# A change to a kernel

A Trainium2 kernel in raw Bass. Each change is traced through the code before it is run; then its result is given, and at the end why.

## The inputs

The reference program's inputs, by name, type and shape:

~~~text
x: float32 [4, 1024, 256]
ctx_768: float32 [4, 77, 192]
mask_BxS2_bk0: bool [4, 77]
g_xattn: float32 [2]
g_ffn: float32 [2]
L0_xattn_ln_x_g: float32 [192]
L0_xattn_ln_x_b: float32 [192]
L0_xattn_ln_l_g: float32 [256]
L0_xattn_ln_l_b: float32 [256]
L0_xattn_qn_g: float32 [64]
L0_xattn_kn_g: float32 [64]
L0_xattn_Wq: float32 [256, 256]
L0_xattn_Wkv: float32 [512, 192]
L0_xattn_Wlkv: float32 [512, 256]
L0_xattn_Wo: float32 [256, 256]
L0_xattn_bo: float32 [256]
L0_ffn_Wr: float32 [256, 64]
L0_ffn_br: float32 [64]
L0_ffn_Wup: float32 [64, 256, 64]
L0_ffn_bup: float32 [64, 64]
L0_ffn_Wgate: float32 [64, 256, 64]
L0_ffn_bgate: float32 [64, 64]
L0_ffn_Wdown: float32 [64, 64, 256]
L0_ffn_bdown: float32 [64, 256]
L1_xattn_Wq: float32 [256, 1024]
L1_xattn_Wk: float32 [192, 1024]
L1_xattn_Wv: float32 [192, 1024]
L1_xattn_Wo: float32 [1024, 256]
L1_xattn_bo: float32 [256]
L1_ffn_clip_x: float32 [1]
L1_ffn_clip_down: float32 [1]
L1_ffn_w_gate: float32 [704, 256]
L1_ffn_w_up: float32 [704, 256]
L1_ffn_w_down: float32 [256, 704]
~~~

## The kernel

This version passes the check below. Parts that the changes do not touch are left out, as marked.

~~~python
from contextlib import ExitStack
import concourse.bass as bass
from concourse import mybir
ALU = mybir.AluOpType
ACT = mybir.ActivationFunctionType
F32 = mybir.dt.float32
F16 = mybir.dt.float16
BF16 = mybir.dt.bfloat16
U32 = mybir.dt.uint32
U8 = mybir.dt.uint8
X = mybir.AxisListType.X
EPS = 1e-5
# ... lines 13 to 18 left out
    def wait_ge(self, name, value):
        if value > self.passed.get(name, 0):
            self.e.wait_ge(self.sems[name], value)
            self.passed[name] = value
# ... lines 23 to 67 left out
def build(nc, I, out):
    ctx = ExitStack()
    with ctx:
        emit(nc, I, out, ctx)
def emit(nc, I, out, ctx):
    S = Counted(nc, ctx)
# ... lines 74 to 79 left out
    xv = I["x"].rearrange("(i p) d -> p i d", p=128)
# ... lines 81 to 83 left out
    def bank(i, n=1):
        return ps[:, i, :] if n == 1 else ps[:, i:i + n, :].rearrange("p b n -> p (b n)")
# ... lines 86 to 90 left out
    L = area(BASE, WORDS)
# ... lines 92 to 102 left out
    KAc, KBc, KM = L.take([4, 4, 77], F16), L.take([4, 4, 77], F16), L.take([4, 77], F16)
# ... lines 104 to 120 left out
    MX, MC = L.take([4, 8]), L.take([4, 8])
    RD = [L.take([4]) for _ in range(2)]
    SETS = []
    for _ in range(2):
        at = L.at
        KQ = [L.take([4, 1024], F16) for _ in range(4)] + [[L.take([8, 4, 65], F16) for _ in range(2)]]
        SETS.insert(0, (at, L.at, KQ))
    assert SETS[0][0] <= WORDS - 8192
    R = area(SETS[0][0], SETS[0][1])
    WL, WC, WO = R.take([2, 768]), R.take([2, 512]), R.take([2, 256])
    U = area(SETS[1][0], SETS[1][1])
    WA, WB, TT = U.take([8, 256]), U.take([2, 1024]), U.take([8, 308])
    cT = U.take([2, 308])
    s0_ = U.at
    SM = [[U.take([4, 308], F16) for _ in range(2)] for _ in range(2)]
    U = area(s0_, SETS[1][1])
    SV = [[U.take([4, 256], F16) for _ in range(2)] for _ in range(2)]
    UF = [area(SETS[1][1] - 308 * (z + 1), SETS[1][1]).take([308]) for z in range(2)]
    assert s0_ + 4 * 616 <= SETS[1][1] - 616
    R = area(q0_, q0_ + 4096)
# ... lines 141 to 145 left out
    T_ = area(TOP, WORDS)
    stg, SC, B1, B2 = T_.take([4096]), T_.take([2048]), T_.take([2048]), T_.take([2048])
    FS_at = T_.at
    SCt, SCt2 = [v.rearrange("p (j h e) -> p j h e", h=2, e=64) for v in (SC, T_.take([2048]))]
# ... lines 150 to 165 left out
    STG = [stg[:, 1024 * i:1024 * i + 1024] for i in range(4)]
# ... lines 167 to 173 left out
    L = area(BASE, TOP)
# ... lines 175 to 180 left out
    PT = [[L.take([10, 128], F16) for _ in range(2)] for _ in range(3)]
# ... lines 182 to 187 left out
    K_ = area(TOP + 5024, WORDS)
    XH = [K_.take([4, 256]) for _ in range(6)] + [Z.take([4, 256]) for _ in range(2)]
    raw = area(TOP + 5024 + 2048, WORDS)
    wg, wu, wd = raw.take([6, 256]), raw.take([6, 256]), raw.take([2, 704])
    L = area(AFTER, TOP)
    WG, WU, WDq = L.take([2, 704], BF16), L.take([2, 704], BF16), L.take([6, 256], BF16)
    sw, s, am, rw = L.take([16]), L.take([24]), L.take([32]), L.take([16])
    H = area(BASE, H_end).take([6, 4096])
    L = area(TOP, TOP + 5024)
    XQ = [L.take([2, 512], BF16) for _ in range(2)]
    FSb = [L.take([512]) for _ in range(2)]
    Y2 = [L.take([4, 256]) for _ in range(2)]
    mg, nmg = L.take([1]), L.take([1])
    SD, dg = L.take([256]), L.take([128])
    hm, sgx = L.take([48]), L.take([12])
    HQ = [area(v, v + 1536).take([6, 512], BF16) for v in HQ_at]
# ... lines 204 to 227 stand in the diff
            n = 72 * b + t
            o += [(n, "SC", b, t), (n + 1.1, "LO", b, t), (n + LAG + 0.9, "GA", b, t)]
        for tg in range(2):
            p = 72 * b + 36 * tg + 35 + LAG + 1
            o += [(p + 1.6, "PA", b, tg, 0), (p + 3.6, "PB", b, tg, 0), (p + 5.6, "PA", b, tg, 1), (p + 7.6, "PB", b, tg, 1)]
        return o
    def routing():
        o = [(0, "RW")]
        for n in range(8):
            p = 216 + (2 + 6.5 * n if n < 6 else 54 if n == 6 else 90)
            o += [(p, "RA", n), (p + 2.5, "RB", n), (p + 4, "RT", n, 0), (p + 4.5, "RT", n, 1), (p + 6, "RC", n), (p + 8, "RD", n)]
        o += [(216 + 32, "SP", 0)]
        ex = [(lv, k) for lv in range(10) for k in range(lv + 1)]
        o += [(216 + 33.5 + 1.5 * n, "SX", 0) + x for n, x in enumerate(ex[:SORT_EARLY])]
        o[0] = (215.5, "RW")
        return [(x[0] + 0.4,) + x[1:] for x in o]
# ... lines 244 to 251 left out
        tg, r = divmod(t, 36)
# ... lines 253 to 255 left out
    for c in range(4):
        for nm, D in (("Wup", UP), ("Wgate", GT)):
            for k in range(2):
                W1JOBS.append((I[nm][128 * k:128 * k + 128, 1024 * c:1024 * c + 1024],
                               D[0][:, k, 1024 * c:1024 * c + 1024], D[1][:, k, 1024 * c:1024 * c + 1024]))
    for c2 in range(8):
        W1JOBS.append((I["Wdown"][512 * c2:512 * c2 + 512, :].rearrange("(c p) d -> p c d", p=128),
# ... lines 263 to 275 left out
    PTL = PT
# ... lines 277 to 306 left out
    for n, (g, c, early) in enumerate(UNITS):
# ... lines 308 to 310 left out
    for src in range(2):
        SIDE += [("round", src, c) for c in (0, 2, 4)]
        SIDE += [("flip", src, k, c0) for k in range(2) for c0 in (0, 4)]
# ... lines 314 to 342 left out
    def tensor(e):
        W = Lane(e, S, "pe_own")
        empty = {b: [] for b in range(8)}
        def claim(*banks):
            for b in banks:
                for name, n in empty[b]:
# ... lines 349 to 358 left out
        for k in range(2):
            mm(bank(0)[:, 0:512], rep(lb[:, k:k + 1], [128, 128]), WL[:, k, 0:512], k == 0, k == 1)
            m = mm(bank(1)[:, 0:256], rep(lb[:, k:k + 1], [128, 128]), WL[:, k, 512:768], k == 0, k == 1)
        m.then_inc(S["first"], 1)
        empty[0] = empty[1] = [("bias", 1)]
        W.wait_ge("const", 5)
        def C0():
# ... lines 366 to 369 left out
            empty[6] = [("bias", 2)]
        def C2():
# ... lines 372 to 376 left out
            empty[4], empty[5] = [("cact", 1), ("ctl", 1)], [("cact", 2), ("ctl", 2)]
        def C3(b):
            bk = 6 + b % 2
            claim(bk)
            W.wait_ge("cact", 2)
            W.wait_ge("ctl", 2)
            W.wait_ge("wsplit", 2)
            for k, n in ((0, 128), (1, 64)):
                m = mm3(bank(bk)[0:77, :], (CTh[0:n, k, b, :], CTl[0:n, k, b, :]), (WCh[0:n, k, :], WCl[0:n, k, :]),
                        k == 0, k == 1)
            m.then_inc(S["first"], 1)
            empty[bk] = [("ckv", 2 * b + 2)]
        def C5(b):
            bk = 4 + b % 2
            claim(bk)
            W.wait_ge("kcn", b + 1)
            for h in range(4):
                m = tp(bank(bk)[:, 77 * h:77 * h + 77], KC[0:77, b, h, :], ident[0:77, 0:77])
            m.then_inc(S["first"], 1)
            empty[bk] = [("cact", 6 + b + 1), ("ctl", 2 + b + 1)]
# ... lines 397 to 403 stand in the diff
            empty[bk] = [("t1e", 8 * ph + c + 1)]
        def PU(i):
            if i < 32:
                h = 4 * (i // 4 % 4) + i % 4
# ... lines 408 to 425 stand in the diff
                W.wait_ge("xn", 4 * n + t + 1)
                m = tp(bank(bk)[:, 128 * t:128 * t + 128], src[:, t, 128 * k:128 * k + 128], ident)
            m.then_inc(S["xT"], 1)
            empty[bk] = [("xTh", 2 * n + k + 1), ("xTl", 2 * n + k + 1)]
        def TU(b, tg, k):
            turned(xh, k, k, 2 * b + tg)
        def PJ(b, tg, t):
            g = 2 * b + tg
            bk = 2 * (t % 2)
            claim(bk, bk + 1)
            W.wait_ge("xTh", 2 * g + 2)
            W.wait_ge("xTl", 2 * g + 2)
            W.wait_ge("wsplit", 1)
            for k in range(2):
                L_ = (XTh[:, k, 128 * t:128 * t + 128], XTl[:, k, 128 * t:128 * t + 128])
                mm3(bank(bk), L_, (WLh[:, k, 0:512], WLl[:, k, 0:512]), k == 0, k == 1)
                m = mm3(bank(bk + 1)[:, 0:256], L_, (WLh[:, k, 512:768], WLl[:, k, 512:768]), k == 0, k == 1)
            m.then_inc(S["pj"], 1)
            empty[bk] = empty[bk + 1] = [("qkv", 2 * (4 * g + t + 1))]
        def TR(b, tg, k):
# ... lines 446 to 452 left out
            m.then_inc(S["tr"], 1)
            empty[bk] = [("qa" if w else "ka", 4 * g + h + 1), ("ql" if w else "kb", 4 * g + h + 1)]
        def MXT_(b, h, j):
            KA, KB, QA, QB, V = SETS[b % 2][2]
# ... lines 457 to 461 left out
            if j == 2:
                W.wait_ge("km", 4 * b + h + 1)
                for i in range(8):
                    m = mm(bank(bk + i // 4)[:, 77 * (i % 4):77 * (i % 4) + 77], QA[0:64, h, 128 * i:128 * i + 128],
                           KM[0:64, h, :], True, True)
# ... lines 467 to 471 left out
            empty[bk] = empty[bk + 1] = [("mxr", m_ + 1)]
        def QBT(b, h):
# ... lines 474 to 480 left out
            empty[bk] = [("qm", 4 * b + h + 1)]
        def SCO(b, t):
            n = 72 * b + t
            _, tg, h, c = steps(n)
            KA, KB, QA, QB, V = SETS[b % 2][2]
# ... lines 486 to 496 left out
            mm(bank(bk)[0:nk_], lb_, QB[0:65, h, q0:q0 + 512], False, True).then_inc(S["sc"], 1)
            empty[bk] = [("p", n + 1)]
        def GA(b, t_):
            n = 72 * b + t_
            _, tg, h, c = steps(n)
            V = SETS[b % 2][2][4]
            sl, bk = n % 8, 6 + h % 2
            nk_ = 128 if c < 8 else 77
            v = [x[:, c, h, :] for x in V] if c < 8 else [VCh[0:77, b, h, :], VCl[0:77, b, h, :]]
            if c == 0:
                claim(bk)
                W.wait_ge("vh", 8 * b + 8)
# ... lines 509 to 522 left out
            empty[bk] = [("o", 8 * b + 4 * tg + h + 1)]
        def PA(b, tg, j):
# ... lines 525 to 531 left out
            empty[7] = [("oth", 2 * g + j + 1), ("otl", 2 * g + j + 1)]
        def PB(b, tg, j):
# ... lines 534 to 540 left out
            empty[7] = [("x1", 4 * g + 2 * j + 1)]
        def RT(g, k):
            turned(xh, k, k, 8 + g)
        def RC(g):
# ... lines 545 to 554 left out
            empty[2 + z] = [("rls", 2 * g + 1)]
        def SPT(p):
            for q in range(2):
# ... lines 558 to 562 left out
                empty[q] = [("fb", 2 * p + q + 1)]
        do = {"C0": C0, "C2": C2, "C3": C3, "C5": C5, "PT": PT, "PU": PU, "PV": PV, "TU": TU, "PJ": PJ, "TR": TR, "MX": MXT_,
              "QB": QBT, "SC": SCO, "GA": GA, "PA": PA, "PB": PB, "RT": RT, "RC": RC, "SP": SPT}
        for x in ORDER:
            if x[0] in do:
                do[x[0]](*x[1:])
# ... lines 569 to 577 left out
        def early(n, gate):
# ... lines 579 to 582 left out
            if gate:
                wide(GT, n, g, c, 6 + n % 2, "gt")
                empty[6 + n % 2] = [("gev", n + 1)]
            else:
                wide(UP, n, g, c, 4 + n % 2, "up")
                empty[4 + n % 2] = [("sil", n + 1)]
        def count(s_):
            T_ = 2 if s_ == 0 else 8
# ... lines 591 to 593 left out
        def rank_equal():
# ... lines 595 to 600 left out
            empty[2] = [("routed", 4)]
# ... lines 602 to 606 left out
        def shares(q):
# ... lines 608 to 613 left out
            empty[q % 2] = [("fD", q + 1)]
        def share(q):
            W.wait_ge("fD", q + 1)
            for h in range(2):
# ... lines 618 to 622 left out
                empty[bk] = [("fsc", 2 * q + h + 1), ("fl", 2 * q + h + 1)]
        SPT(1)
        for q in range(4):
# ... lines 626 to 631 left out
            empty[bk] = [("sS", q + 1)]
# ... lines 633 to 648 left out
        def widen(w, turned_before):
# ... lines 650 to 657 left out
            empty[w % 2] = [("sil", w + 1)]
        def narrow(n):
# ... lines 660 to 677 left out
            if c == 31:
                empty[b0], empty[b0 + 1] = [("my", DONE[g] + 1)], [("my", DONE[g] + 2)]
        just_turned, wide_last = False, EARLY - 1
        for x in EXPERTS:
            if x[0] == "widen":
                n, wide_last = x[1:]
                widen(wide_last, just_turned)
                empty[2 + wide_last % 2] = [("hf", 2 * n + 1)]
# ... lines 686 to 691 left out
        def sim(i):
# ... lines 693 to 697 left out
            for n, (n0, n1) in enumerate(SL):
# ... lines 699 to 702 left out
                empty[n] = [("sf", 3 * i + n + 1)]
            m.then_inc(S["sim"], 1)
        def gather1(j):
            b, T_ = j // 8, PTL[j % 3]
            claim(6)
            W.wait_ge("ph", 3 * j + 3)
# ... lines 709 to 714 left out
            empty[6] = [("y1", j + 1)]
        def flip(j):
            W.wait_ge("pn", j + 1)
            for n, c0 in enumerate((0, 4, 8)):
                claim(3 + n)
                for c in range(c0, min(c0 + 4, 10)):
                    r_ = 128 if c < 9 else 80
                    m = tp(bank(3 + n)[0:r_, 128 * (c - c0):128 * (c - c0) + 128], LP[j % 3][:, 128 * c:128 * c + r_], ident)
                m.then_inc(S["pf"], 1)
                empty[3 + n] = [("ph", 3 * j + n + 1), ("pl", 3 * j + n + 1)]
        def side(x):
            if x[0] == "flip":
                src, k, c0 = x[1:]
                claim(7)
                W.wait_ge("wq", 6 * src + 6)
                for c in range(c0, 4 if c0 == 0 else 6):
                    r_ = 128 if c < 5 else 64
                    m = tp(bank(7)[:, 128 * (c - c0):128 * (c - c0) + r_], (wg, wu)[src][0:r_, c, 128 * k:128 * k + 128],
                           ident[0:r_, 0:r_])
                m.then_inc(S["wt"], 1)
                empty[7] = [("wc", 4 * src + 2 * k + c0 // 4 + 1)]
            elif x[0] == "flipd":
# ... lines 737 to 744 left out
                empty[7] = [("wc", 9 + x[1] // 2)]
# ... lines 746 to 756 left out
        def whole_max(n):
# ... lines 758 to 762 left out
            empty[7] = [("wmd", 3 * n + 3)]
        def whole(g):
            W.wait_ge("xq", g + 1)
            for k in range(2):
# ... lines 767 to 770 left out
                empty[6 + k] = [("xqe", 2 * g + k + 1)]
# ... lines 772 to 774 left out
        for n in range(48):
# ... lines 776 to 783 left out
            empty[n % 3], empty[3 + n % 3] = [("fsl", n + 1)], [("fh", n + 1)]
# ... lines 785 to 791 left out
        for g in range(8):
# ... lines 793 to 802 left out
            empty[b0] = empty[b0 + 1] = [("y2", g + 1)]
    def vector(e):
        W = Lane(e, S, "dve_own")
        def tt(o, a, b, op):
            return e.tensor_tensor(o, a, b, op)
# ... lines 808 to 828 left out
        def normed(dst, g, done="xn"):
            for i in range(4 * g, 4 * g + 4):
                ts(dst[:, i % 4, :], xs[:, i, :], mv[:, i, 0:1], rst[:, i:i + 1], ALU.subtract,
                   ALU.mult).then_inc(S[done], 1)
        def turned_lo(XTh_, XTl_, k, bk, n):
            W.wait_ge("xTh", 2 * n + k + 1)
            tt(XTl_[:, k, :], bank(bk), XTh_[:, k, :], ALU.subtract).then_inc(S["xTl"], 1)
        def WLT():
# ... lines 837 to 839 left out
            for k in range(2):
                m = ts(WL[:, k, :], WL[:, k, :], lg[:, k:k + 1], None, ALU.mult)
            W.after(W.own(m))
            for k in range(2):
                m = cp(WLh[:, k, :], WL[:, k, :])
            W.after(W.own(m))
            for k in range(2):
                m = tt(WLl[:, k, :], WL[:, k, :], WLh[:, k, :], ALU.subtract)
            m.then_inc(S["wsplit"], 1)
        def C0():
# ... lines 850 to 862 left out
            ts(mc[0:77], mc[0:77], 1.0, 1e30, ALU.subtract, ALU.mult)
# ... lines 864 to 866 left out
        def C1():
# ... lines 868 to 870 left out
            for b in range(4):
                ts(cx[0:77, b, :], cx[0:77, b, :], cmv[0:77, b, 0:1], crs[0:77, b:b + 1], ALU.subtract,
                   ALU.mult).then_inc(S["cxn"], 1)
            for k in range(2):
# ... lines 875 to 880 left out
                tt(WOl[:, k, :], WO[:, k, :], WOh[:, k, :], ALU.subtract)
                m = tt(WCl[0:n, k, :], WC[0:n, k, :], WCh[0:n, k, :], ALU.subtract)
# ... lines 883 to 886 left out
        def C2():
            for k, bk, n in ((0, 4, 128), (1, 5, 64)):
                h, l = CTh[0:n, k].rearrange("p b j -> p (b j)"), CTl[0:n, k].rearrange("p b j -> p (b j)")
                W.wait_ge("cact", k + 1)
                tt(l, bank(bk)[0:n, 0:308], h, ALU.subtract).then_inc(S["ctl"], 1)
        def C3(b):
# ... lines 893 to 900 left out
        def square(b):
            W.wait_ge("cact", 2 + b + 1)
            red(css[0:77, b, :], csq[0:77], ALU.add).then_inc(S["css"], 1)
        def C4():
            square(3)
            W.wait_ge("ckv", 8)
            a = W.own(cp(VCh[0:77, :, :, 0:64], VC[0:77]))
            W.wait_ge("css", 5)
            ts(css[0:77], css[0:77], 1.0 / 64, 1e-16, ALU.mult, ALU.max).then_inc(S["css"], 1)
            W.after(a)
            tt(VCl[0:77, :, :, 0:64], VC[0:77], VCh[0:77, :, :, 0:64], ALU.subtract)
            W.wait_ge("const", 7)
            for b in range(4):
                tt(KC[0:77, b].rearrange("p h (u d) -> p h u d", u=2), rep(KR[0:77, b].unsqueeze(2), [77, 4, 2, 64]),
                   rep(css[0:77, b, :].unsqueeze(2).unsqueeze(3), [77, 4, 2, 64]), ALU.mult).then_inc(S["kcn"], 1)
        def C5(b):
# ... lines 917 to 922 stand in the diff
            stats(g, folded=True)
        def NO(b, tg):
            g = 2 * b + tg
            W.wait_ge("rstd", g + 1)
            W.wait_ge("xT", 2 * g)
            normed(xh, g)
        def TU(b, tg, k):
            turned_lo(XTh, XTl, k, k, 2 * b + tg)
        def EV(b, tg, t):
            n = 8 * b + 4 * tg + t + 1
            bk = 2 * (t % 2)
            W.wait_ge("pj", n)
            W.wait_ge("nk", 2 * (2 * b + tg))
            tt(QK[:, t].rearrange("p w d -> p (w d)"), bank(bk), bL[:, 0:512], ALU.add).then_inc(S["qkv"], 1)
            W.wait_ge("vl", n - 2)
            tt(V32[t % 2].rearrange("p h d -> p (h d)"), bank(bk + 1)[:, 0:256], bL[:, 512:768], ALU.add).then_inc(S["qkv"], 1)
            if t:
                squares(b, tg, t - 1)
        def squares(b, tg, t):
            W.wait_ge("sq", 8 * b + 4 * tg + t + 1)
            red(SS[tg][:, t, :], SQ, ALU.add).then_inc(S["ss"], 1)
        def RN(b, tg):
            squares(b, tg, 3)
            W.wait_ge("ss", 8 * b + 4 * tg + 4)
            ts(SS[tg], SS[tg], 1.0 / 64, 1e-16, ALU.mult, ALU.max).then_inc(S["ssv"], 1)
            if tg == 0 and b < 2:
# ... lines 949 to 956 stand in the diff
                e.memset(V[0][:, :, :, 64], 1.0)
                e.memset(V[1][:, :, :, 64], 0.0)
        def NR(b, tg):
            W.wait_ge("rn", 2 * b + tg + 1)
            for w in (1, 0):
                W.wait_ge("tr", 8 * (2 * b + tg) - 4 * w)
                tt(ND[:, :, 4 * w:4 * w + 4, 0:64], QK[:, :, 4 * w:4 * w + 4, :], rep(SS[tg][:, :, 4 * w:4 * w + 4].unsqueeze(3), [128, 4, 4, 64]), ALU.mult).then_inc(S["nk"], 1)
        def TR(b, tg, k):
            KA, KB, QA, QB, V = SETS[b % 2][2]
            w, h = divmod(k, 4)
            n, bk, c0 = 8 * b + 4 * tg + h + 1, k % 4, 512 * tg
            if w == 0:
                W.wait_ge("ka", n)
                tt(KB[0:64, h, c0:c0 + 512], bank(bk)[0:64], KA[0:64, h, c0:c0 + 512], ALU.subtract).then_inc(S["kb"], 1)
            else:
                W.wait_ge("qa", n)
                stt(QA[64:128, h, c0:c0 + 512], bank(bk)[64:128], g2[64:128], QA[64:128, h, c0:c0 + 512], ALU.mult,
                    ALU.subtract).then_inc(S["ql"], 1)
        def KMT(b, h):
            KA, KB, QA, QB, V = SETS[b % 2][2]
            W.wait_ge("mx", 36 * (b - 1) + 9 * h + 3)
            W.wait_ge("cact", 10)
            W.after(W.own(tt(KM[0:64, h, :], KAc[0:64, b, h, :], mb[0:64, 77 * b:77 * b + 77], ALU.mult)))
            W.wait_ge("ka", 8 * b + h + 1)
            stt(KM[0:64, h, :], mn[0:64, 77 * b:77 * b + 77], KA[0:64, h, 0:1], KM[0:64, h, :], ALU.mult,
                ALU.add).then_inc(S["km"], 1)
            W.wait_ge("qa", 8 * b + 5 + h)
            cp(QB[0:64, h, :], QA[0:64, h, :]).then_inc(S["qc"], 1)
        def MXT_(b, h, j):
# ... lines 986 to 992 left out
            else:
                red(MX[:, h, j - (j > 2):j - (j > 2) + 1], v, ALU.max).then_inc(S["mxr"], 1)
        def NEG(b, h):
            W.wait_ge("mxr", 36 * b + 9 * h + 9)
            W.after(W.own(tt(MX[:, h, :], MX[:, h, :], MC[:, h, :], ALU.max)))
            ts(MN[:, h, :], MX[:, h, :], -1.0, None, ALU.mult).then_inc(S["mn"], 1)
        def GA(b, t):
# ... lines 1000 to 1006 left out
            W.after(W.own(e.reciprocal(RD[h % 2], acc[:, :, 64])))
            W.wait_ge("py", 4 * g - 1)
            tt(O[:, :, 64 * h:64 * h + 64], acc[:, :, 0:64], rep(RD[h % 2].unsqueeze(2), [128, 4, 64]),
               ALU.mult).then_inc(S["o"], 1)
        def PA(b, tg, j):
            g = 2 * b + tg
            W.wait_ge("oth", 2 * g + j + 1)
            tt(OTl, bank(7).rearrange("p (t n) -> p t n", t=4), OTh, ALU.subtract).then_inc(S["otl"], 1)
# ... lines 1015 to 1022 left out
        def RW():
            W.wait_ge("w1", 48)
            W.after(W.own(cp(WR[0], wr)))
            tt(WR[1], wr, WR[0], ALU.subtract).then_inc(S["wrs"], 1)
        def RA(g):
# ... lines 1028 to 1035 left out
        def RC(g):
# ... lines 1037 to 1042 left out
            tt(lgt[z], lgt[z], rep(rsm[z][:, 0:4].unsqueeze(2), [128, 4, 64]), ALU.subtract).then_inc(S["rls"], 1)
        def RD_(g):
# ... lines 1045 to 1053 left out
            if done:
                m.then_inc(S[done], 1)
            else:
                W.after(W.own(m))
        def spread(c0, c1, k, src, dst, done=None):
            sv, dv = [v[:, c0:c1].rearrange("p (n a k) -> p n a k", a=2, k=k) for v in (src, dst)]
            exchange(sv[:, :, 0, :], sv[:, :, 1, :], dv[:, :, 0, :], dv[:, :, 1, :], done)
        def mirror(c0, c1, k, src, dst):
            sv, dv = [v[:, c0:c1].rearrange("p (n w) -> p n w", w=2 * k) for v in (src, dst)]
            exchange(sv[:, :, 0:k], sv[:, :, k:2 * k][:, :, ::-1], dv[:, :, 0:k], dv[:, :, k:2 * k])
        def SX(p, lv, k):
            n = lv * (lv + 1) // 2 + k
            src, dst = (B1, B2) if n % 2 == 0 else (B2, B1)
            if n == 0:
                W.wait_ge("fb", 2 * p + 2)
            if k == 0:
# ... lines 1070 to 1076 stand in the diff
            if x[0] in do:
                do[x[0]](*x[1:])
        W.wait_ge("rsc", 8)
        W.wait_ge("w1", 112)
        W.after(W.own(cp(BD[0], bd)))
        tt(BD[1], bd, BD[0], ALU.subtract)
        W.after(W.own(cp(dup[:, 0:64], ident[:, 0:64])))
        a = W.own(tt(dup[:, 0:64], dup[:, 0:64], ident[:, 64:128], ALU.add))
        b_ = W.own(e.memset(low, 0.0))
        W.after(a)
        cp(dup[:, 64:128], dup[:, 0:64])
        W.after(b_)
        cp(low[:, 64:128], ident[:, 0:64])
        def group_norm(g):
            W.wait_ge("xT", 2 * (16 + g))
            normed(mxh, g % 8)
# ... lines 1093 to 1100 left out
        for n, (lv, k) in enumerate([(lv, k) for lv in range(10) for k in range(lv + 1)]):
# ... lines 1102 to 1139 left out
        for s_ in range(11):
            T_ = 2 if s_ == 0 else 8
# ... lines 1142 to 1156 left out
        W.after(W.own(tt(cum, cum, tot, ALU.subtract)))
# ... lines 1158 to 1172 left out
        ts(GTB, SC, TH[:, 0:1], None, ALU.is_gt).then_inc(S["routed"], 1)
        W.after(W.own(ts(EQ, SC, TH[:, 0:1], None, ALU.is_equal)))
        e.tensor_tensor_scan(CS, rep(ones[:, 0:1], [128, 2048]), EQ, 0.0, ALU.mult, ALU.add).then_inc(S["routed"], 1)
        W.wait_ge("cnt", 13)
        W.after(W.own(tt(msm[:, 2:3], TH[:, 1:2], bank(0)[:, 0:1], ALU.subtract)))
        W.after(W.own(tt(msm[:, 3:4], msm[:, 2:3], bank(1)[:, 0:1], ALU.subtract)))
        W.after(W.own(stt(EQ, CS, msm[:, 3:4], EQ, ALU.is_le, ALU.mult)))
        W.after(W.own(tt(EQ, EQ, GTB, ALU.add)))
        tt(EQ, EQ, SC, ALU.mult).then_inc(S["routed"], 1)
        def share_lo(n):
            q, h = divmod(n, 2)
            c0 = 2048 * h + 512 * q
            W.wait_ge("fsc", n + 1)
            tt(FS[64:128, c0:c0 + 512], bank(2 + n % 2)[64:128], FS[64:128, c0:c0 + 512], ALU.subtract).then_inc(S["fl"], 1)
# ... lines 1187 to 1205 left out
        def low_half(n):
            W.wait_ge("hh", n + 1)
            tt(Hl[n % 3], HQ4[n % 4], Hh[n % 3], ALU.subtract).then_inc(S["hl"], 1)
# ... lines 1209 to 1250 left out
        def side(x):
# ... lines 1252 to 1262 left out
            elif x[0] == "round":
# ... lines 1264 to 1270 left out
                for r_, v in at:
                    ts(v, v, MAGIC, 127.0, ALU.subtract, ALU.min).then_inc(S["wq"], 1)
        for x in ATTEND:
# ... lines 1274 to 1312 left out
            elif x[0] == "rest":
                j = x[1]
                for n, (r_, u0, c0, c1) in enumerate(((128, 0, 0, 4), (128, 0, 4, 8), (128, 0, 8, 9), (80, 1, 9, 10))):
                    bk = min(n, 2)
                    W.wait_ge("ph", 3 * j + bk + 1)
                    m = tt(PT[j % 3][1][0:r_, c0:c1, :],
                           bank(3 + bk)[0:r_, 128 * u0:128 * (u0 + c1 - c0)].rearrange("p (c t) -> p c t", t=128),
                           PT[j % 3][0][0:r_, c0:c1, :], ALU.subtract)
# ... lines 1321 to 1381 left out
        for g in range(8):
# ... lines 1383 to 1386 left out
            ts(HQ[g % 2][0:64, 5, :], H[0:64, 5, 512 * g:512 * g + 512], MAGIC, None, ALU.subtract).then_inc(S["qhb"], 1)
# ... lines 1388 to 1390 left out
    def scalar(e):
        W = Lane(e, S, "act_own")
        def fn(o, i, f, bias=0.0, scale=1.0):
            return e.activation(o, i, f, bias=bias, scale=scale)
        def turned_hi(XTh_, k, bk, n):
            W.wait_ge("xT", 2 * n + k + 1)
            e.copy(XTh_[:, k, :], bank(bk)).then_inc(S["xTh"], 1)
        def load(name, dst, src):
            e.dma_start(dst, src).then_inc(S[name], 16)
        load("gate", gat[:, 0:2], I["g_xattn"].partition_broadcast(128))
        load("gate", gat[:, 2:4], I["g_ffn"].partition_broadcast(128))
        load("wB", cx[0:77], I["ctx"].rearrange("b j c -> j b c"))
        for k in range(2):
            n = 128 - 64 * k
            load("wB", WC[0:n, k, :], I["WkvT"][128 * k:128 * k + n, :])
            load("wB", cb[0:n, k:k + 1], I["ln_x_b"][128 * k:128 * k + n].unsqueeze(1))
            load("wB", cg[0:n, k:k + 1], I["ln_x_g"][128 * k:128 * k + n].unsqueeze(1))
        W.wait_ge("gate", 32)
        fn(gat[:, 4:8], gat[:, 0:4], ACT.Tanh).then_inc(S["gates"], 1)
        def C2():
            W.wait_ge("first", 3)
            for k, bk, n in ((0, 4, 128), (1, 5, 64)):
                e.copy(CTh[0:n, k].rearrange("p b j -> p (b j)"), bank(bk)[0:n, 0:308]).then_inc(S["cact"], 1)
        def C3(b):
            W.wait_ge("ckv", 2 * b + 1)
            W.wait_ge("css", 1 + b)
            fn(csq[0:77], KR[0:77, b], ACT.Square).then_inc(S["cact"], 1)
        def C5(b):
            W.wait_ge("first", 7 + b + 1)
            e.copy(KAc[:, b], bank(4 + b % 2)[:, 0:308].rearrange("p (h j) -> p h j", h=4)).then_inc(S["cact"], 1)
        def PT(ph, c):
            W.wait_ge("t1", 8 * ph + c + 1)
            e.activation(TT[:, c, :], bank(4 + c % 4)[:, 0:308], ACT.Copy, scale=1.0 if ph else 0.125).then_inc(S["t1e"], 1)
        def PU(i):
            u = i - 1
            if not 0 <= u < 32:
                return
# ... lines 1428 to 1436 stand in the diff
                return
            z = u // 4 % 2
            W.wait_ge("u", 33 + u)
# ... lines 1440 to 1460 stand in the diff
        def NR(b, tg):
            for w in range(2):
                W.wait_ge("nk", 2 * (2 * b + tg) + w + 1)
                v = ND[:, :, 4 - 4 * w:8 - 4 * w, :]
                e.copy(v[:, :, :, 64:128], v[:, :, :, 0:64]).then_inc(S["nk2"], 1)
        def TR(b, tg, k):
            KA, KB, QA, QB, V = SETS[b % 2][2]
            w, h = divmod(k, 4)
            n, bk, c0 = 8 * (2 * b + tg) + k + 1, k % 4, 512 * tg
            W.wait_ge("tr", n)
            if w == 0:
                e.copy(KA[:, h, c0:c0 + 512], bank(bk)).then_inc(S["ka"], 1)
            else:
                e.activation(QA[:, h, c0:c0 + 512], bank(bk), ACT.Copy, scale=g2).then_inc(S["qa"], 1)
        def QBT(b, h):
            QB = SETS[b % 2][2][3]
            W.wait_ge("mt", 4 * b + h + 1)
            e.copy(QB[64:65, h, :], bank(1 + 2 * (h % 2)).bitcast(F16)[64:65, :]).then_inc(S["qm"], 1)
        def SCO(b, t):
# ... lines 1480 to 1484 left out
                W.wait_ge("ctl", 6)
            W.wait_ge("ga", n - 7)
            W.wait_ge("sc", n + 1)
            fn(PH[n % 8][0:nk_], o, ACT.Exp, bias=bias)
            W.wait_ge("lo", n - 4)
            fn(P[n % 5][0:nk_], o, ACT.Exp, bias=bias).then_inc(S["p"], 1)
        def PA(b, tg, j):
            W.wait_ge("py", 4 * (2 * b + tg) + 2 * j + 1)
            e.copy(OTh, bank(7).rearrange("p (t n) -> p t n", t=4)).then_inc(S["oth"], 1)
        def RT(g, k):
            turned_hi(RXT[g % 2][0], k, k, 8 + g)
        def RC(g):
            W.wait_ge("rls", 2 * g + 2)
            fn(ex[g % 2], lgt[g % 2], ACT.Exp).then_inc(S["rex"], 1)
        def SPT(p):
# ... lines 1500 to 1506 stand in the diff
                do[x[0]](*x[1:])
        SPT(1)
        for q in range(4):
            W.wait_ge("sT", q + 1)
            e.copy(SC[:, 512 * q:512 * q + 512], bank(4 + q)).then_inc(S["sS"], 1)
        def weight(n):
            src, hi, lo = W1JOBS[n]
            z = (n + 1) % 4
            st = STG[z] if len(src.shape) == 2 else STG[z].rearrange("p (c d) -> p c d", c=4)
            W.wait_ge("g%d" % z, 16 * (n // 4 + 1))
            e.copy(hi, st).then_inc(S["wh"], 1)
        def group_turn(g, k, bk):
            turned_hi(MXT[g % 2][0], k, bk, 16 + g)
        def keep(n):
            W.wait_ge("gev", n + 1)
# ... lines 1522 to 1533 left out
        def share(q):
            for n in (2 * q, 2 * q + 1):
                h = n % 2
                c0 = 2048 * h + 512 * q
                W.wait_ge("fd", n + 1)
                e.copy(FS[:, c0:c0 + 512], bank(2 + n % 2))
                e.copy(FR[64 * h:64 * h + 64, 512 * q:512 * q + 512], bank(2 + n % 2)[64 * h:64 * h + 64]).then_inc(S["fsc"], 1)
# ... lines 1541 to 1557 left out
        def high_half(n):
            W.wait_ge("nar", n - 2)
            W.wait_ge("hf", 2 * n + 2)
            e.copy(Hh[n % 3], HQ4[n % 4]).then_inc(S["hh"], 1)
# ... lines 1562 to 1576 left out
        def side(x):
# ... lines 1578 to 1580 left out
            elif x[0] == "flip":
                src, k, c0 = x[1:]
                n = 4 * src + 2 * k + c0 // 4 + 1
                wdt = 512 if c0 == 0 else 192
                W.wait_ge("wt", n)
                e.copy((WG, WU)[src][:, k, 128 * c0:128 * c0 + wdt], bank(7)[:, 0:wdt]).then_inc(S["wc"], 1)
            elif x[0] == "flipd":
                c, src2 = x[1], bank(7).rearrange("p (u n) -> p u n", u=2)
                W.wait_ge("wt", 9 + c // 2)
                if c < 4:
                    e.copy(WDq[:, c:c + 2, :], src2).then_inc(S["wc"], 1)
                else:
                    e.copy(WDq[:, c, :], src2[:, 0, :])
                    e.copy(WDq[0:64, c + 1, :], src2[0:64, 1, :]).then_inc(S["wc"], 1)
        for x in ATTEND:
# ... lines 1596 to 1605 left out
            elif x[0] == "flip":
                j = x[1]
                W.wait_ge("av", j - 2)
                for n, (r_, u0, c0, c1) in enumerate(((128, 0, 0, 4), (128, 0, 4, 8), (128, 0, 8, 9), (80, 1, 9, 10))):
                    bk = min(n, 2)
                    W.wait_ge("pf", 3 * j + bk + 1)
                    m = e.copy(PTL[j % 3][0][0:r_, c0:c1, :],
                               bank(3 + bk)[0:r_, 128 * u0:128 * (u0 + c1 - c0)].rearrange("p (c t) -> p c t", t=128))
                    if n != 2:
                        m.then_inc(S["ph"], 1)
# ... lines 1616 to 1647 left out
    def gpsimd(e):
        W = Lane(e, S, "pool_own")
        def power(o, n, done):
            e.tensor_tensor(o, o, half[0:o.shape[0], 0:n], ALU.pow).then_inc(S[done], 1)
        e.memset(ident, 1.0).then_inc(S["const"], 1)
        W.wait_ge("const", 1)
        e.affine_select(out=ident, in_=ident, compare_op=ALU.is_equal, fill=0.0, base=0, pattern=[[-1, 128]],
                        channel_multiplier=1).then_inc(S["const"], 1)
        e.memset(ones, 1.0).then_inc(S["const"], 1)
        e.memset(zero, 0.0).then_inc(S["const"], 1)
        e.memset(half, -0.5).then_inc(S["const"], 1)
        W.wait_ge("const", 5)
        def C0():
            W.wait_ge("css", 1)
            power(crs[0:77], 4, "const")
        def C4():
            W.wait_ge("css", 6)
# ... lines 1665 to 1689 stand in the diff
            e.tensor_tensor(V[1][:, i, :, 0:64], V32[t % 2], V[0][:, i, :, 0:64], ALU.subtract).then_inc(S["vl"], 1)
        def RN(b, tg):
            W.wait_ge("ssv", 2 * b + tg + 1)
            power(SS[tg].rearrange("p i h -> p (i h)"), 32, "rn")
        def LO(b, t):
            n = 72 * b + t
            nk_ = 128 if steps(n)[3] < 8 else 77
            W.wait_ge("p", n + 1)
            e.tensor_tensor(PL[n % 8][0:nk_], P[n % 5][0:nk_], PH[n % 8][0:nk_], ALU.subtract).then_inc(S["lo"], 1)
        def RA(g):
            W.wait_ge("var", 8 + g + 1)
            power(rst[:, 4 * g:4 * g + 4], 4, "rstd")
        def RD_(g):
# ... lines 1703 to 1709 stand in the diff
        W.wait_ge("rsc", 8)
        W.after(W.own(e.memset(up64[0:64], 1.0)))
        e.affine_select(out=up64[0:64], in_=up64[0:64], compare_op=ALU.is_gt, fill=0.0, base=0, pattern=[[1, 64]],
                        channel_multiplier=-1).then_inc(S["const"], 1)
        e.iota(io[0:64], [[1, 64]], base=0, channel_multiplier=0, allow_small_or_imprecise_dtypes=True).then_inc(S["const"], 1)
        for n, (src, hi, lo) in enumerate(W1JOBS):
            z = (n + 1) % 4
            st = STG[z] if len(src.shape) == 2 else STG[z].rearrange("p (c d) -> p c d", c=4)
            W.wait_ge("wh", n + 1)
            e.tensor_tensor(lo, st, hi, ALU.subtract).then_inc(S["wl"], 1)
        def rstd(g, n, var, done):
            W.wait_ge(var, n + 1)
            power(rst[:, 4 * g:4 * g + 4], 4, done)
        rstd(0, 16, "var", "rstd")
        for x in ATTEND:
            if x[0] == "side" and x[1] == ("begin", 0):
# ... lines 1726 to 1749 left out
    def sync(e):
        W = Lane(e, S, "sp_own")
        def load(name, dst, src):
            e.dma_start(dst, src).then_inc(S[name], 16)
        load("wA", WL[:, :, 0:256], I["WqT"].rearrange("(k p) n -> p k n", p=128))
        load("wA", WL[:, :, 256:768], I["WlkvT"].rearrange("(k p) n -> p k n", p=128))
        for k in range(2):
            load("wA", lg[:, k:k + 1], I["ln_l_g"][128 * k:128 * k + 128].unsqueeze(1))
            load("wA", lb[:, k:k + 1], I["ln_l_b"][128 * k:128 * k + 128].unsqueeze(1))
        load("xin0", xs[:, 0:8, :], xv[:, 0:8, :])
        load("wB", WO, I["WoT"].rearrange("(k p) n -> p k n", p=128))
        load("wB", boB, I["bo0"].partition_broadcast(128))
        load("wB", mu, I["mask"].rearrange("b j -> (b j)").partition_broadcast(128))
        for b in range(4):
            load("wB", mcu[0:77, b:b + 1], I["mask"][b].unsqueeze(1))
        for k in range(2):
            load("wB", g2[64 * k:64 * k + 64, :], I["qn_g"].unsqueeze(1))
            load("wB", kg[64 * k:64 * k + 64, :], I["kn_g"].unsqueeze(1))
        for k, n in ((0, 128), (1, 64)):
# ... lines 1769 to 1790 stand in the diff
        for k in range(2):
            load("w1", wr[:, k, :], I["Wr"][128 * k:128 * k + 128, :])
        load("w1", brB, I["br"].partition_broadcast(128))
        W.wait_ge("rsc", 8)
        W.wait_ge("rsc2", 8)
        for k in range(2):
            load("w1", bd[64 * k:64 * k + 64, :], I["bdown"])
        load("w1", bup, I["bup"])
        load("w1", bgt, I["bgate"])
        for n, (src, hi, lo) in enumerate(W1JOBS):
            z = (n + 1) % 4
            st = STG[z] if len(src.shape) == 2 else STG[z].rearrange("p (c d) -> p c d", c=4)
            W.wait_ge("wl", n - 3)
            load("g%d" % z, st, src)
        W.wait_ge("routed", 1)
        load("swap", B2[0:64], B1[64:128])
# ... lines 1807 to 1830 left out
        for n, (g, c, _) in enumerate(UNITS):
# ... lines 1832 to 1844 left out
        load("w2", bo1B, I["bo1"].partition_broadcast(128))
        for dst, nm in ((wg, "wgate"), (wu, "wup")):
            load("w2", dst[:, 0:5, :], I[nm][0:640, :].rearrange("(c p) d -> p c d", p=128))
            load("w2", dst[0:64, 5, :], I[nm][640:704, :])
        load("w2", wd, I["wdown"].rearrange("(k p) i -> p k i", p=128))
        load("w2", s[:, 0:1], I["clip_x"].partition_broadcast(128))
        load("w2", s[:, 1:2], I["clip_down"].partition_broadcast(128))
# ... lines 1852 to 1876 left out
def kernel(**inputs):
# ... lines 1878 to 1905 left out
    arrays, I = {}, {}
    for k, a in A.items():
        arrays["in_" + k] = a
        I[k] = nc.dram_tensor("in_" + k, a.shape, mybir.dt.from_np(a.dtype), kind="ExternalInput").ap()
    o = nc.dram_tensor("out", (4096, 256), F32, kind="ExternalOutput").ap()
    build(nc, I, o)
    r = run_bass_kernel_spmd(nc, [arrays], core_ids=[0])
    return r.results[0]["out"].reshape(4, 1024, 256)
~~~

## The check

Each version is built for the chip and then run in the instruction-level simulator with its race detector on. The run must end, and the outputs must be finite and agree with the reference within bounds. A version can fail by a data race, a semaphore race, a deadlock, NaN or inf, wrong values, a read of memory that it has not written, or a refusal by the build. The simulator fills memory that was never written with NaN and refuses most reads of bytes that still belong to an earlier tile.

## Change 1, to the kernel above

~~~diff
--- before.py
+++ after.py
@@ -204,24 +204,26 @@
     LAG = 7
     def front(b):
         o = []
-        for tg, (st, no, tu, pj, rn, nr, tr) in enumerate(((0, 2, 3.5, 6.5, 12.3, 16, 19), (5, 8, 10.9, 17, 22.8, 27, 30))):
-            o += [(st, "ST", b, tg), (no, "NO", b, tg), (tu, "TU", b, tg, 0), (tu + 0.5, "TU", b, tg, 1)]
+        for tg, (st, no, tu, pj, rn, nr, tr) in enumerate(((-4, -1, 4, 8, 16.5, 20.5, 23.5),
+                                                          (0, 8, 15, 31, 39, 43, 45))):
+            o += [(st, "ST", b, tg), (no, "NO", b, tg), (tu, "TU", b, tg, 0), (tu + 1, "TU", b, tg, 1)]
             for t in range(4):
-                o += [(pj + 1.3 * t, "PJ", b, tg, t), (pj + 1.3 * t + 1, "EV", b, tg, t)]
+                p = pj + 2 * t
+                o += [(p, "PJ", b, tg, t), (p + 1.2, "EV", b, tg, t), (p + 1.5, "VH", b, tg, t)]
             o += [(rn, "RN", b, tg), (nr, "NR", b, tg)]
-            o += [(tr + 0.6 * k, "TR", b, tg, k) for k in range(8)]
+            o += [(tr + 0.9 * k, "TR", b, tg, k) for k in range(8)]
         for h in range(4):
-            p = 35 + 11 * h
-            o += [(p - 2, "KM", b, h)] + [(p + 1.1 * m, "MX", b, h, m) for m in range(9)]
-            o += [(p + 10.3, "NEG", b, h), (p + 12.5, "QB", b, h)]
+            p = 52.5 + 7 * h
+            o += [(p - 2, "KM", b, h)] + [(p + 0.77 * m, "MX", b, h, m) for m in range(9)]
+            o += [(p + 7.5, "NEG", b, h), (p + 10, "QB", b, h)]
         return [(72 * (b - 1) + x[0] + 0.2,) + x[1:] for x in o]
     def setup():
         o = [(0.2, "WL"), (1, "C0"), (4.1, "C1"), (6, "C2")] + [(9 + 2 * b, "C3", b) for b in range(4)]
         o += [(18, "C4")] + [(20 + b, "C5", b) for b in range(4)]
         u = [("PT", 0, c) for c in range(8)] + [("PU", i) for i in range(34)]
         u += [("PT", 1, c) for c in range(8)] + [("PV", i) for i in range(66)]
-        o += [(8 + 63 * n / len(u),) + x for n, x in enumerate(u)]
-        return [(x[0] - 72 + 0.3,) + x[1:] for x in o]
+        o += [(12 + 64 * n / len(u),) + x for n, x in enumerate(u)]
+        return [(x[0] - 77 + 0.3,) + x[1:] for x in o]
     def back(b):
         o = []
         for t in range(72):
@@ -397,7 +399,7 @@
         def PT(ph, c):
             bk = 4 + c % 4
             claim(bk)
-            W.wait_ge("pw", 32 + 48 * ph + 48)
+            W.wait_ge("pw", 64 + 32 * ph)
             for k, n in ((0, 128), (1, 64)):
                 m = mm(bank(bk)[:, 0:308], WB[0:n, k, 128 * c:128 * c + 128], cT[0:n, k, :], k == 0, k == 1)
             m.then_inc(S["t1"], 1)
@@ -408,18 +410,20 @@
                 o, c, dk, bk = 64 * (h % 2), h // 2, i // 16, 4 + i % 4
                 claim(bk)
                 W.wait_ge("t1e", 8)
+                W.wait_ge("pa", 16)
                 m = mm(bank(bk)[:, 0:308], WA[o:o + 64, c, 128 * dk:128 * dk + 128], TT[o:o + 64, c, :], True, True)
                 m.then_inc(S["u"], 1)
-                empty[bk] = [("uh", i + 1)]
+                empty[bk] = [("ul", i // 2 + 1)] if i % 2 == 0 else [("uh", i + 1)]
         def PV(i):
             if i < 64:
                 h = 4 * (i // 4 % 4) + i % 4
                 o, c, b, bk = 64 * (h % 2), h // 2, i // 16, 4 + i % 4
                 claim(bk)
                 W.wait_ge("t1e", 16)
+                W.wait_ge("pa", 32)
                 m = mm(bank(bk)[0:77, 0:256], TT[o:o + 64, c, 77 * b:77 * b + 77], WA[o:o + 64, c, :], True, True)
                 m.then_inc(S["u"], 1)
-                empty[bk] = [("uh", 33 + i)]
+                empty[bk] = [("ul", 16 + i // 2 + 1)] if i % 2 == 0 else [("uh", 33 + i)]
         def turned(src, k, bk, n):
             claim(bk)
             for t in range(4):
@@ -917,6 +921,22 @@
             W.wait_ge("cact", 6 + b + 1)
             tt(KBc[0:64, b], bank(4 + b % 2)[:, 0:308].rearrange("p (h j) -> p h j", h=4)[0:64], KAc[0:64, b],
                ALU.subtract).then_inc(S["ctl"], 1)
+        def PU(i):
+            u = i - 1
+            if not 0 <= u < 32 or u % 2:
+                return
+            z, c0 = u // 4 % 2, 77 * (u % 4)
+            W.wait_ge("uh", u + 1)
+            tt(SM[z][1][:, :, c0:c0 + 77], bank(4 + u % 4)[:, 0:308].rearrange("p (b j) -> p b j", b=4),
+               SM[z][0][:, :, c0:c0 + 77], ALU.subtract).then_inc(S["ul"], 1)
+        def PV(i):
+            u = i - 1
+            if not 0 <= u < 64 or u % 2:
+                return
+            z = u // 4 % 2
+            W.wait_ge("uh", 33 + u)
+            tt(SV[z][1][0:77, u % 4, :], bank(4 + u % 4)[0:77, 0:256], SV[z][0][0:77, u % 4, :],
+               ALU.subtract).then_inc(S["ul"], 1)
         def ST(b, tg):
             g = 2 * b + tg
             W.wait_ge("xin%d" % b, 16)
@@ -949,8 +969,7 @@
                 KA, KB, QA, QB, V = SETS[b][2]
                 W.wait_ge("wsplit", 2)
                 if b == 1:
-                    W.wait_ge("u", 96)
-                    W.wait_ge("ul", 96)
+                    W.wait_ge("ulp", 48)
                     W.wait_ge("st0", 384)
                     W.wait_ge("st1", 384)
                 e.memset(KB[64:65], 1.0)
@@ -1070,7 +1089,7 @@
                 mirror(1024 * p, 1024 * p + 1024, 1 << lv, src, dst)
             else:
                 spread(1024 * p, 1024 * p + 1024, 1 << (lv - k), src, dst)
-        do = {"WL": WLT, "C0": C0, "C1": C1, "C2": C2, "C3": C3, "C4": C4, "C5": C5, "ST": ST, "NO": NO, "TU": TU, "EV": EV,
+        do = {"WL": WLT, "C0": C0, "C1": C1, "C2": C2, "C3": C3, "C4": C4, "C5": C5, "PU": PU, "PV": PV, "ST": ST, "NO": NO, "TU": TU, "EV": EV,
               "RN": RN, "NR": NR, "TR": TR, "KM": KMT, "MX": MXT_, "NEG": NEG, "GA": GA, "PA": PA, "PB": PB, "RW": RW, "RA": RA,
               "RB": RB, "RT": RT, "RC": RC, "RD": RD_, "SX": SX}
         for x in ORDER:
@@ -1428,9 +1447,11 @@
             z, c0 = u // 4 % 2, 77 * (u % 4)
             W.wait_ge("u", u + 1)
             W.wait_ge("st%d" % z, 32 * (u // 8))
-            e.copy(SM[z][0][:, :, c0:c0 + 77], bank(4 + u % 4)[:, 0:308].rearrange("p (b j) -> p b j", b=4))
-            W.wait_ge("ul", u - 1)
-            e.copy(UF[u % 2], bank(4 + u % 4)[:, 0:308]).then_inc(S["uh"], 1)
+            m = e.copy(SM[z][0][:, :, c0:c0 + 77], bank(4 + u % 4)[:, 0:308].rearrange("p (b j) -> p b j", b=4))
+            if u % 2:
+                W.wait_ge("ulp", u // 2 - 1)
+                m = e.copy(UF[u // 2 % 2], bank(4 + u % 4)[:, 0:308])
+            m.then_inc(S["uh"], 1)
         def PV(i):
             u = i - 1
             if not 0 <= u < 64:
@@ -1440,21 +1461,26 @@
             if u == 0:
                 W.wait_ge("st1", 128)
             W.wait_ge("st%d" % z, 128 + 32 * (u // 8))
-            e.copy(SV[z][0][0:77, u % 4, :], bank(4 + u % 4)[0:77, 0:256])
-            W.wait_ge("ul", 31 + u)
-            e.copy(UF[u % 2][0:77, 0:256], bank(4 + u % 4)[0:77, 0:256]).then_inc(S["uh"], 1)
+            m = e.copy(SV[z][0][0:77, u % 4, :], bank(4 + u % 4)[0:77, 0:256])
+            if u % 2:
+                W.wait_ge("ulp", 16 + u // 2 - 1)
+                m = e.copy(UF[u // 2 % 2][0:77, 0:256], bank(4 + u % 4)[0:77, 0:256])
+            m.then_inc(S["uh"], 1)
         def TU(b, tg, k):
             turned_hi(XTh, k, k, 2 * b + tg)
         def EV(b, tg, t):
-            V = SETS[b % 2][2][4]
-            i, n = 4 * tg + t, 8 * b + 4 * tg + t + 1
+            n = 8 * b + 4 * tg + t + 1
             W.wait_ge("qkv", 2 * n - 1)
             W.wait_ge("ss", n - 1)
             fn(SQ, QK[:, t], ACT.Square).then_inc(S["sq"], 1)
+        def VH(b, tg, t):
+            V = SETS[b % 2][2][4]
+            i, n = 4 * tg + t, 8 * b + 4 * tg + t + 1
             W.wait_ge("qkv", 2 * n)
             W.wait_ge("ga", 72 * (b - 1))
             if b == 1 and i == 0:
-                W.wait_ge("ul", 96)
+                W.wait_ge("ul", 48)
+                W.wait_ge("ulp", 48)
                 W.wait_ge("st0", 384)
                 W.wait_ge("st1", 384)
             e.copy(V[0][:, i, :, 0:64], V32[t % 2]).then_inc(S["vh"], 1)
@@ -1500,7 +1526,7 @@
             for q in range(2):
                 W.wait_ge("fp", 2 * p + q + 1)
                 e.copy(B1[:, 128 * (8 * p + 4 * q):128 * (8 * p + 4 * q) + 512], bank(q)).then_inc(S["fb"], 1)
-        do = {"C2": C2, "C3": C3, "C5": C5, "PT": PT, "PU": PU, "PV": PV, "TU": TU, "EV": EV, "NR": NR, "TR": TR, "QB": QBT, "SC": SCO,
+        do = {"C2": C2, "C3": C3, "C5": C5, "PT": PT, "PU": PU, "PV": PV, "TU": TU, "EV": EV, "VH": VH, "NR": NR, "TR": TR, "QB": QBT, "SC": SCO,
               "PA": PA, "RT": RT, "RC": RC, "SP": SPT}
         for x in ORDER:
             if x[0] in do:
@@ -1665,25 +1691,25 @@
             power(css[0:77].rearrange("p b h -> p (b h)"), 16, "const")
         def PU(i):
             u = i - 2
-            if not 0 <= u < 32:
+            if not 0 <= u < 32 or u % 2 == 0:
                 return
             z, c0 = u // 4 % 2, 77 * (u % 4)
             W.wait_ge("uh", u + 1)
-            e.tensor_tensor(SM[z][1][:, :, c0:c0 + 77], UF[u % 2].rearrange("p (b j) -> p b j", b=4),
-                            SM[z][0][:, :, c0:c0 + 77], ALU.subtract).then_inc(S["ul"], 1)
+            e.tensor_tensor(SM[z][1][:, :, c0:c0 + 77], UF[u // 2 % 2].rearrange("p (b j) -> p b j", b=4),
+                            SM[z][0][:, :, c0:c0 + 77], ALU.subtract).then_inc(S["ulp"], 1)
         def PV(i):
             u = i - 2
-            if not 0 <= u < 64:
+            if not 0 <= u < 64 or u % 2 == 0:
                 return
             z = u // 4 % 2
             W.wait_ge("uh", 33 + u)
-            e.tensor_tensor(SV[z][1][0:77, u % 4, :], UF[u % 2][0:77, 0:256], SV[z][0][0:77, u % 4, :],
-                            ALU.subtract).then_inc(S["ul"], 1)
+            e.tensor_tensor(SV[z][1][0:77, u % 4, :], UF[u // 2 % 2][0:77, 0:256], SV[z][0][0:77, u % 4, :],
+                            ALU.subtract).then_inc(S["ulp"], 1)
         def ST(b, tg):
             g = 2 * b + tg
             W.wait_ge("var", g + 1)
             power(rst[:, 4 * g:4 * g + 4], 4, "rstd")
-        def EV(b, tg, t):
+        def VH(b, tg, t):
             V = SETS[b % 2][2][4]
             i, n = 4 * tg + t, 8 * b + 4 * tg + t + 1
             W.wait_ge("vh", n)
@@ -1703,7 +1729,7 @@
             j, h = sorted_at(g)
             W.wait_ge("rsc", g + 1)
             e.tensor_copy(SCt2[:, 4 * (g % 4):4 * (g % 4) + 4, g // 4, :], SCt[:, j:j + 4, h, :]).then_inc(S["rsc2"], 1)
-        do = {"C0": C0, "C4": C4, "PU": PU, "PV": PV, "ST": ST, "EV": EV, "RN": RN, "LO": LO, "RA": RA, "RD": RD_}
+        do = {"C0": C0, "C4": C4, "PU": PU, "PV": PV, "ST": ST, "VH": VH, "RN": RN, "LO": LO, "RA": RA, "RD": RD_}
         for x in ORDER:
             if x[0] in do:
                 do[x[0]](*x[1:])
@@ -1769,22 +1795,26 @@
             load("pw", cT[0:n, k, :], I["ctxT"][128 * k:128 * k + n, :])
         for ph, (na, nb) in enumerate((("Wq1T", "Wk1"), ("Wo1", "Wv1"))):
             if ph:
-                W.wait_ge("u", 32)
-            load("pw", WA, I[na].rearrange("(c p) d -> p c d", p=128))
+                W.wait_ge("t1", 8)
             for k, n in ((0, 128), (1, 64)):
                 load("pw", WB[0:n, k, :], I[nb][128 * k:128 * k + n, :])
+            if ph:
+                W.wait_ge("u", 32)
+            load("pa", WA, I[na].rearrange("(c p) d -> p c d", p=128))
             if ph == 0:
                 for b in range(1, 4):
                     load("xin%d" % b, xs[:, 8 * b:8 * b + 8, :], xv[:, 8 * b:8 * b + 8, :])
                 for j in range(8):
                     z, dk, hh = j % 2, j // 4, j % 4
-                    W.wait_ge("ul", 4 * j + 4)
+                    W.wait_ge("ul", 2 * j + 2)
+                    W.wait_ge("ulp", 2 * j + 2)
                     for n in range(2):
                         load("st%d" % z, MQD[n, dk, :, :, 308 * hh:308 * hh + 308], SM[z][n])
             else:
                 for j in range(16):
                     z, b, q = j % 2, j // 4, j % 4
-                    W.wait_ge("ul", 32 + 4 * j + 4)
+                    W.wait_ge("ul", 16 + 2 * j + 2)
+                    W.wait_ge("ulp", 16 + 2 * j + 2)
                     for n in range(2):
                         load("st%d" % z, VWD[n, b, 308 * q:308 * q + 308, :].rearrange("(h j) d -> j h d", j=77), SV[z][n][0:77])
         W.wait_ge("tr", 64)
~~~

### Trace

**Step 1. The hunks in order.**
- `front`: new times for ST, NO, TU, PJ, EV, RN, NR, TR, KM, MX, NEG and QB, plus a new item "VH". `setup`: the PT/PU/PV chain starts at 12, and all setup is shifted by -77.
- Tensor `PT`: `pw` threshold becomes `64 + 32 * ph`. `PU`/`PV`: new wait on `pa` (16, 32), and even units release banks 4 and 6 through `ul`.
- Vector: new `PU`/`PV` write `SM[z][1]`/`SV[z][1]` from PSUM for even u and increment `ul`. `RN` waits `ulp` 48. The `do` table gains PU and PV.
- Scalar: `UF` is written for odd u only, indexed `u // 2 % 2`. `EV` is split into `EV` and `VH`, with waits `ul` 48 and `ulp` 48. The `do` table gains VH.
- GpSimd: handles odd u only, increments `ulp`, and EV is renamed VH.
- Sync: WB is loaded first on `pw` after `t1` 8, WA on `pa` after `u` 32. Staging stores wait on both `ul` and `ulp`.

**Step 2. Load counts.** `pw` gets cT 2×16 = 32, then WB 32, so 64 in phase 0 and 96 in phase 1. These match `64 + 32 * ph`. `pa` gets 16 and 32. Can a phase 1 increment meet the `pw` 64 wait? Phase 1 WB is issued only after `t1` 8, which Tensor raises after passing that wait. `pa` 32 likewise follows `u` 32. Overwriting WB needs the matmuls of the eight phase 0 PT items complete, which is `t1` 8. Overwriting WA needs the PU matmuls complete, which is `u` 32. Both are present.

**Step 3. Unit counts.** In PU, even u = 0, 2, ..., 30 give `ul` 1..16, and odd u give `ulp` 1..16. PV adds 32 to each, so both end at 48. The item lists run to PU(33) and PV(65). Vector uses u = i-1 and GpSimd u = i-2, so u = 31 and u = 63 are reached.
Bank release: Tensor i = 0 sets `("ul", 1)`, i = 14 sets 8, PV i = 0 sets 17, PV i = 62 sets 48. Vector's increment for u is number u/2+1 (+16 in PV), so these agree. Odd i uses `uh` i+1 or 33+i. Scalar raises `uh` once per u, on its last copy.

**Step 4. Do Scalar and Vector meet in one bank?** For even u Vector waits `uh` u+1, raised by Scalar's only copy from that bank. The two reads are sequential, and Tensor returns only after `ul`. For odd u Scalar alone reads. The Trainium skill's PSUM page makes even read against read on one bank and quadrant a collision; this wait closes it. The new operation has one PSUM input and an fp16 SBUF output, shapes [128,4,77] and [77,256], all legal for Vector.

**Step 5. Reuse of SM and SV.** Scalar waits `st%d` at `32 * (u // 8)` before its hi copy. Vector and GpSimd write the lo half only after `uh`, so they inherit that wait. Sync stores group j after `ul` 2j+2 and `ulp` 2j+2. For j = 0 these are u = 2 and u = 3; for j = 7, u = 30 and u = 31 (16 each). In PV j = 15 needs 48 and 48. Scalar's hi writes are covered through `uh`. For PV's first write over SM, Scalar waits st1 128 and `st%d` 128. Everything is stored by then.

**Step 6. Reuse of UF.** With m = u//2, `UF[m%2]` was last read by m-2, whose `ulp` value is m-1, the value awaited. At PV m = 0 the wait is 15, which is PU m = 14, the last user of UF[0]. At PV m = 1 the wait is 16, PU m = 15. The indices of both engines agree.

**Step 7. SETS[1] handed to batch 1.** RN dropped `u` 96. Its memset of KB row 64 lies over WB. `ulp` 48 follows `uh` 96, which follows `u` 96, so Tensor's reads are done. Vector's own SV writes are covered by st0/st1 384 (128 + 8×32 each), whose stores waited for `ul` 48. Scalar VH waits `ul`, `ulp`, st0 and st1 before V[0]; GpSimd's V[1] follows `vh`.

**Step 8. Does any engine wait on something later in the order?** Tensor PU(i) needs u = i-4, evacuated in item PU(i-3). Scalar in item PU(i) needs GpSimd's u-4, in item PU(i-3). C5(0) at -56.7 comes after PU(6); bank 4 was last used by PU(4), evacuated in PU(5). C5(3) at -53.7 claims bank 5 from PU(9), released in PU(10). C3(3) at -61.7 takes bank 7 from PT c = 3, released by `t1e` in the same item. No cycle.

**Step 9. EV and VH.** Vector EV t waits `vl` n-2, from VH(t-2) at 2(t-2)+1.5, before 2t+1.2. Scalar EV's `ss` n-1 comes from Vector's EV t, whose `sq` n-1 is from the earlier item. The next write of V32[t%2] follows `vl`, and GpSimd's `vl` follows `vh`, so both readers are done.

**Step 10. Batch schedule.** VH(2,0,0) stands at 81.7 and needs `ga` 72; GA(0,71) stands at 78.9. NO(b,1) at 8 follows TU(b,0) at 4 and 5, and waits `xT` 2g. TU(b,1) at 15 follows the last PJ(b,0) at 14. Tensor matmuls complete in order, as the Trainium skill's tensor page states, so `xT` shows that XTh is no longer read. KM(b,0) at 50.5 precedes TR(b,1,7) at 51.3: a stale QA? It needs `qa` 8b+5, from k = 4 at 48.6, and the `cp` takes only head 0. MX starts at 52.5, after all TR.

**Step 11. Packed heads.** NEG(b,h) at p+7.5 now falls after MX(b,h+1,0) at p+7. The columns are indexed by h, and `mxr` 36b+9h+9 is still an increment of Vector's own past work. QB(b,h) is at 62.5, 69.5, 76.5 and 83.5, against score starts 72, 81, 90 and 99, so each is early enough. QB(0,3) at 11.7 uses bank 3, shared with PJ(1,0,1) at 10.2 and its EV at 11.4. The claim lines of QBT are left out; the item order is consistent.

**Step 12. Setup against batch 0.** C1 at -72.6 stays far before RN(0,0) at -55.3, which waits `wsplit` 2 before touching the WL/WC/WO region. C items keep their mutual order, so `first`, `cact`, `ctl` and `const` counts hold. The contents of `area(q0_, ...)` are left out.

**Step 13. Weighing.** No fault follows from the printed lines. The riskiest new access is Vector's read of banks 4 and 6 beside Scalar, closed by `W.wait_ge("uh", u + 1)` and the `("ul", i // 2 + 1)` release. Remaining risk lies in overlays and semaphore numbers that are not printed. The forecast is a pass.

Verdict before the run: it passes the check (chance of passing: 85 in 100).

### Result

The version passed the check.

## Why change 1 passed

A near version failed with a semaphore race:

~~~text
SemaphoreRace: PE (I-1264) waits for semaphore $103 pw >= 64, which can be met by SP (I-70) (incremented it to 16), SP (I-71) (incremented it to 32), SP (I-72) (incremented it to 48), SP (I-73) (incremented it to 64) and also by SP (I-71) (incremented it to 32), SP (I-72) (incremented it to 48), SP (I-73) (incremented it to 64), SP (I-74) (incremented it to 80): on hardware the wait may pass after either.
~~~

From that version to this one (the hunks that bear on the fault; one other is left out):

~~~diff
--- before.py
+++ after.py
@@ -399,5 +400,5 @@
             bk = 4 + c % 4
             claim(bk)
-            W.wait_ge("pw", 64 + 48 * ph)
+            W.wait_ge("pw", 64 + 32 * ph)
             for k, n in ((0, 128), (1, 64)):
                 m = mm(bank(bk)[:, 0:308], WB[0:n, k, 128 * c:128 * c + 128], cT[0:n, k, :], k == 0, k == 1)
@@ -410,5 +411,5 @@
                 claim(bk)
                 W.wait_ge("t1e", 8)
-                W.wait_ge("pw", 80)
+                W.wait_ge("pa", 16)
                 m = mm(bank(bk)[:, 0:308], WA[o:o + 64, c, 128 * dk:128 * dk + 128], TT[o:o + 64, c, :], True, True)
                 m.then_inc(S["u"], 1)
@@ -420,5 +421,5 @@
                 claim(bk)
                 W.wait_ge("t1e", 16)
-                W.wait_ge("pw", 128)
+                W.wait_ge("pa", 32)
                 m = mm(bank(bk)[0:77, 0:256], TT[o:o + 64, c, 77 * b:77 * b + 77], WA[o:o + 64, c, :], True, True)
                 m.then_inc(S["u"], 1)
@@ -1800,5 +1801,5 @@
             if ph:
                 W.wait_ge("u", 32)
-            load("pw", WA, I[na].rearrange("(c p) d -> p c d", p=128))
+            load("pa", WA, I[na].rearrange("(c p) d -> p c d", p=128))
             if ph == 0:
                 for b in range(1, 4):
~~~

The change loads WB before WA so that `PT` can start without WA. The easy mistake is to leave both on one counter. Here `pw` carries only cT and WB before `W.wait_ge("pw", 64 + 32 * ph)`: two loads plus two, 4 × 16 = 64. Phase 1 adds 32, giving 96, and its WB loads are issued only after `W.wait_ge("t1", 8)`, which Tensor raises after passing the 64 wait. WA counts on `load("pa", WA, ...)`; its second load follows `u` 32, after the `pa` 16 wait.

The near version had `load("pw", WA, ...)`, so a fifth load, SP I-74, could be in flight on `pw` while PE waited for 64. The message says I-70 to I-73 can meet that wait, and so can a set including I-74. WB or cT could then still be arriving. The rule comes from the message. The Trainium skill's DMA page agrees: with DMAs in flight on one semaphore, a later DMA's early engine completions can fill the count.

The kernel before the change also shared `pw`, but waited for all 80, with nothing further issued on `pw` until `u` 32.

On a chip. No chip run of this version is shown, and a pass in the simulator leaves that open.

The trace in hindsight. The forecast was right. Step 2 decided it: it counts 64, 96, `pa` 16 and 32, asks whether a later increment can meet an earlier wait, and closes this with `t1` 8 and `u` 32.

Step 9 is false at the first trips: "`ss` n-1 comes from Vector's EV t" holds for t = 1 to 3. At t = 0 the value comes from `squares(b, tg, 3)` in the previous group's `RN`, or is 0 for the first group. That item is earlier, so the conclusion stands. Likewise its "`vl` n-2, from VH(t-2)" holds for t = 2 and 3; at t = 0 and 1 the value comes from the previous group's VH at t = 2 and 3, or is not above 0 for the first group, which is again earlier.

Step 11 leaves the claim lines of `QBT` open and step 12 the contents of `area(q0_, ...)`; both lean on left-out lines. The pass settles them for the simulator only.

To carry over. When loads are reordered so that a consumer waits for only some of them, check that no later load on the same semaphore can be in flight during that wait before the counted loads have completed: it needs its own semaphore, or an issue gate behind the wait or behind the completion of the counted loads.
